# A change to a kernel

A Trainium2 kernel in raw Bass. Each change is traced through the code before it is run; then its result is given, and at the end why.

## The inputs

From the reference program:

~~~python
kernel_name = 'mk_early_fusion_d4_tok_img256_r4_1fc1f6'
~~~

The reference program's inputs, by name, type and shape:

~~~text
x: float32 [8, 3, 96, 96]
txt: float32 [8, 128, 64]
L0_tok_W: float32 [64, 768]
L0_tok_b: float32 [64]
L0_attn_in_proj_w: float32 [256, 64]
L0_attn_in_proj_b: float32 [256]
L0_attn_conv_w: float32 [128, 4]
L0_attn_conv_b: float32 [128]
L0_attn_x_proj_w: float32 [48, 128]
L0_attn_dt_proj_w: float32 [128, 16]
L0_attn_dt_proj_b: float32 [128]
L0_attn_A_log: float32 [128, 16]
L0_attn_D_ssm: float32 [128]
L0_attn_out_proj_w: float32 [64, 128]
L0_attn_out_proj_b: float32 [64]
L0_attn_ln1_g: float32 [64]
L0_attn_ln1_b: float32 [64]
L0_attn_fc1_w: float32 [256, 64]
L0_attn_fc1_b: float32 [256]
L0_attn_fc2_w: float32 [64, 256]
L0_attn_fc2_b: float32 [64]
L0_attn_ln2_g: float32 [64]
L0_attn_ln2_b: float32 [64]
L0_ffn_W1: float32 [64, 256]
L0_ffn_b1: float32 [256]
L0_ffn_Wg: float32 [256, 8]
L0_ffn_bg: float32 [8]
L0_ffn_Wd: float32 [8, 256, 64]
L0_ffn_bd: float32 [8, 64]
L1_attn_Wks: float32 [8, 64, 32]
L1_attn_Wqs: float32 [8, 64, 32]
L1_attn_Wvs: float32 [8, 64, 64]
L1_attn_Wo: float32 [8, 64, 64]
L1_ffn_hl_w: float32 [4, 16, 64]
L1_ffn_hl_b: float32 [4, 16]
L1_ffn_wq: float32 [4, 4, 16, 16]
L1_ffn_wk: float32 [4, 16, 16]
L1_ffn_wv: float32 [4, 16, 16]
L1_ffn_gate_w: float32 [4, 4, 64]
L1_ffn_gate_b: float32 [4, 4]
L1_ffn_ln_g: float32 [16]
L1_ffn_ln_b: float32 [16]
L1_ffn_fc1_w: float32 [16, 16]
L1_ffn_fc1_b: float32 [16]
L1_ffn_fc2_w: float32 [16, 16]
L1_ffn_fc2_b: float32 [16]
L1_ffn_fnorm_g: float32 [16]
L1_ffn_fnorm_b: float32 [16]
L1_ffn_fgate_w: float32 [4, 64]
L2_attn_w_qkv: float32 [1536, 64]
L2_attn_w_out: float32 [64, 512]
L2_attn_b_out: float32 [64]
L2_ffn_ln1_w: float32 [64]
L2_ffn_ln2_w: float32 [64]
L2_ffn_wq: float32 [64, 64]
L2_ffn_wk: float32 [32, 64]
L2_ffn_wv: float32 [32, 64]
L2_ffn_wo: float32 [64, 64]
L2_ffn_router_w: float32 [8, 64]
L2_ffn_w1: float32 [8, 170, 64]
L2_ffn_w2: float32 [8, 64, 170]
L2_ffn_w3: float32 [8, 170, 64]
L3_attn_Wq: float32 [64, 512]
L3_attn_bq: float32 [512]
L3_attn_Wk: float32 [64, 512]
L3_attn_bk: float32 [512]
L3_attn_Wv: float32 [64, 512]
L3_attn_bv: float32 [512]
L3_attn_Wo: float32 [512, 64]
L3_attn_bo: float32 [64]
L3_ffn_gamma: float32 [64]
L3_ffn_beta: float32 [64]
L3_ffn_Wr: float32 [64, 8]
L3_ffn_br: float32 [8]
L3_ffn_W1: float32 [8, 64, 128]
L3_ffn_b1: float32 [8, 128]
L3_ffn_W2: float32 [8, 128, 64]
L3_ffn_b2: float32 [8, 64]
~~~

## The kernel

This version passes the check below. Parts that the changes do not touch are left out, as marked.

~~~python
import math
from contextlib import ExitStack
import numpy as np
import concourse.bass as bass
from concourse import mybir
F32 = mybir.dt.float32
BF16 = mybir.dt.bfloat16
I32 = mybir.dt.int32
U32 = mybir.dt.uint32
ALU = mybir.AluOpType
ACT = mybir.ActivationFunctionType
X = mybir.AxisListType.X
# ... lines 13 to 15 left out
N_IMG = GRID * GRID
N_TXT = 128
SEQ = N_IMG + N_TXT
TP = SEQ // 2
D = 64
G = 2
U = 2 * G
COLS = G * SEQ
GROUPS = 2
PASSES = B // (G * GROUPS)
PDIM = PATCH * PATCH * IMG_C
KC = PDIM // 128
DI, NST, DTR, DCONV = 128, 16, 16, 4
# ... lines 29 to 35 left out
        self.sem, self.n = sem, 0
# ... lines 37 to 47 left out
def allocate(nc, ctx, w):
    def sb(name, shape, dt=F32):
        return ctx.enter_context(nc.sbuf_tensor(name, shape, dt))
    w.banks = ctx.enter_context(nc.psum_tensor("banks", [128, 8, BANK], F32))
# ... lines 52 to 64 left out
    w.sel_bc = sb("sel_bc", [96, 2 * NST, 128], BF16)
    w.rope_cos = sb("rope_cos", [128, SEQ])
    w.rope_sin = sb("rope_sin", [128, SEQ])
# ... lines 68 to 70 left out
    w.inT = sb("inT", [128, 2 * DI])
    w.conv_w = sb("conv_w", [DI, DCONV])
    w.conv_b = sb("conv_b", [DI, 1])
    w.xp_dtT = sb("xp_dtT", [DI, DTR])
    w.xp_bcT = sb("xp_bcT", [DI, 3, 2 * NST])
    w.dtT = sb("dtT", [DTR, DI])
    w.dt_b = sb("dt_b", [DI, 1])
    w.A = sb("A", [DI, NST])
    w.D_ssm = sb("D_ssm", [DI, 1])
    w.outT = sb("outT", [DI, D])
# ... lines 81 to 112 left out
    w.a2_M = sb("a2_M", [128, G * GROUPS, D])
# ... lines 114 to 134 left out
def load_weights(nc, d, w, loaded_p):
    with ExitStack() as ctx:
        def sb(name, shape, dt=F32):
            return ctx.enter_context(nc.sbuf_tensor(name, shape, dt))
# ... lines 139 to 148 left out
        n_xp = sb("n_xp", [DTR + 2 * NST, DI])
        n_dt = sb("n_dt", [DI, DTR])
        n_out = sb("n_out", [D, DI])
# ... lines 152 to 174 left out
        n_sel_bc = sb("n_sel_bc", [96, 2 * NST, 128])
# ... lines 176 to 179 left out
        a_pos = sb("a_pos", [DI, NST])
        zeroed, loaded_s, to_turn_in, to_narrow_in = map(sem, ("zeroed", "loaded_s", "to_turn_in", "to_narrow_in"))
# ... lines 182 to 184 left out
        image_in, tok_in, tok_turned, tok_copied, tok_ps, feat_ready, img_turned, img_ready = map(
# ... lines 186 to 301 left out
        for b in range(G * GROUPS):
# ... lines 303 to 406 left out
        def _(dve):
# ... lines 408 to 438 left out
            dve.tensor_scalar(w.inT[0:D + 1, DI:2 * DI], w.inT[0:D + 1, DI:2 * DI], 0.5, None, ALU.mult)
# ... lines 440 to 466 left out
        def _(act):
            for i in range(1, len(fours), 2):
                act.wait_ge(turned, i + 1)
                for j, (src, dst) in enumerate(fours[i]):
                    r, c = src.shape
                    ins = act.activation(dst, slot(i, j, c, r), ACT.Copy)
# ... lines 473 to 475 left out
            for dst, src in ((w.sel_bc[:, :, :], n_sel_bc[:, :, :]), (w.sel_expert[:, :], n_sel_expert[:, :]),
                             (w.maskQ[:, :], n_maskQ[:, :]), (w.ident_b[:, :], w.ident[:, 0:TP])):
                act.activation(dst, src, ACT.Copy)
# ... lines 479 to 482 left out
    eng.wait_ge(steps.sem, steps.n - back)
def normalize(dve, steps, groups, eps, var_ready, rstd_ready, base, centre=True, ready=None):
    back = len(groups) - 1
    f = groups[0][0].shape[2]
    if centre:
        for src, dst, squares, sums in groups:
            steps.did(dve.tensor_reduce(sums, src, X, ALU.add))
        for src, dst, squares, sums in groups:
            wait_back(steps, dve, back)
            steps.did(dve.scalar_tensor_tensor(out=dst, in0=wide(sums, f), scalar=1.0 / f, in1=src,
                                               op0=ALU.mult, op1=ALU.subtract, reverse1=True))
    for src, dst, squares, sums in groups:
        if centre:
            wait_back(steps, dve, back)
        x = dst if centre else src
        steps.did(dve.tensor_tensor(squares, x, x, ALU.mult))
    for src, dst, squares, sums in groups:
        wait_back(steps, dve, back)
        steps.did(dve.tensor_reduce(sums, squares, X, ALU.add))
    for i, (src, dst, squares, sums) in enumerate(groups):
        wait_back(steps, dve, back - i)
        dve.tensor_scalar(sums, sums, 1.0 / f, eps, ALU.mult, ALU.add).then_inc(var_ready, 1)
    for i, (src, dst, squares, sums) in enumerate(groups):
        dve.wait_ge(rstd_ready, base + i + 1)
        ins = dve.tensor_tensor(dst, dst if centre else src, wide(sums, f), ALU.mult)
        if ready is None:
            steps.did(ins)
        else:
            ins.then_inc(ready, 1)
def roots(pool, w, all_sums, var_ready, rstd_ready, base):
    for i, sums in enumerate(all_sums):
        pool.wait_ge(var_ready, base + i + 1)
        half = w.neg_half[0:sums.shape[0], 0:sums.shape[1]]
        pool.tensor_tensor(sums, sums, half, ALU.pow).then_inc(rstd_ready, 1)
def tiles(t, g):
    return t[:, g * U:(g + 1) * U, :]
def turn_tokens(pe, w, bank, src):
    f = src.shape[2]
    for u in range(U):
        last = pe.transpose(w.psum[bank][0:f, u * TP:(u + 1) * TP], src[:, u, :], w.ident[0:TP, 0:TP])
    return last
def tok(nc, d, w, p):
    NB = G * GROUPS
    with ExitStack() as ctx:
        text_in, placed = ctx.enter_context(nc.semaphore("text_in")), ctx.enter_context(nc.semaphore("placed"))
        block = ctx.enter_context(nc.Block())
        @block.sync
        def _(sp):
            txt = d["txt"][bass.ds(p * NB, NB)]
            sp.dma_start(w.h[N_IMG:TP, 0:2 * NB:2, :], txt[:, 0:TP - N_IMG].rearrange("b t k -> t b k")
                         ).then_inc(text_in, 16)
            sp.dma_start(w.h[:, 1:2 * NB:2, :], txt[:, TP - N_IMG:N_TXT].rearrange("b t k -> t b k")
                         ).then_inc(text_in, 16)
            sp.wait_ge(text_in, 32)
        @block.vector
        def _(dve):
            dve.tensor_copy(w.h[0:N_IMG, 0:2 * NB:2, :], w.img_tok[:, bass.ds(p * NB, NB), :]).then_inc(placed, 1)
            dve.wait_ge(placed, 1)
        return text_in, placed
def mamba(nc, d, w):
    Q = NST * GROUPS
    with ExitStack() as ctx:
        def sb(name, shape, dt=F32):
            return ctx.enter_context(nc.sbuf_tensor(name, shape, dt))
        sems = []
        def sem(name):
            sems.append(ctx.enter_context(nc.semaphore(name)))
            return sems[-1]
        NT = GROUPS * U
        squares = sb("squares", [TP, NT, D])
        sums = sb("sums", [TP, NT])
        xi_pad = sb("xi_pad", [DI, GROUPS, G, DCONV - 1 + SEQ])
        conv = sb("conv", [DI, GROUPS, G, SEQ])
        xi = sb("xi", [DI, GROUPS, COLS])
        gate = sb("gate", [DI, GROUPS, COLS])
        dt_low = sb("dt_low", [DTR, GROUPS, COLS])
        expo = sb("expo", [DI, GROUPS, COLS])
        rest = sb("rest", [DI, GROUPS, COLS])
        dt = sb("dt", [DI, GROUPS, COLS])
        dtx = sb("dtx", [DI, GROUPS, COLS])
# ... lines 563 to 569 stand in the diff
        prod = sb("prod", [DI, 3, COLS])
        y = sb("y", [DI, GROUPS, COLS])
        mix = sb("mix", [TP, NT, D])
        hid = sb("hid", [128, GROUPS, 2, COLS])
        ffn = sb("ffn", [TP, NT, D])
        v_step, a_step = Steps(sem("v_step")), Steps(sem("a_step"))
        var_ready, rstd_ready, xn_ready, turned, xT_ready = map(sem, ("var", "rstd", "xn_ready", "turned", "xT_ready"))
        xz_ps, pad_ready, gate_ready, conv_ready, xi_ready = map(sem, ("xz", "pad_ready", "gate_ready", "conv_ready", "xi_ready"))
        bcd_ps, low_ready, dt_ps, soft_ready, dt_ready, parts_ready = map(
            sem, ("bcd", "low_ready", "dt_ps", "soft_ready", "dt_ready", "parts_ready"))
        b_ps, c_ps, decay_ready, drive_ready, scanned, prod_ready, y_sum = map(
# ... lines 581 to 595 stand in the diff
            for q in range(Q):
# ... lines 597 to 603 stand in the diff
            norm_roots(2)
        @block.tensor
        def _(pe):
            for g in range(GROUPS):
                pe.wait_ge(xn_ready, g + 1)
                turn_tokens(pe, w, g, tiles(w.xn, g)).then_inc(turned, 1)
            for g in range(GROUPS):
                pe.wait_ge(xT_ready, g + 1)
                for c in range(2):
                    pe.matmul(ps[2 + 2 * g + c][:, 0:COLS], w.inT[:, c * DI:(c + 1) * DI], w.xT[:, g, :],
                              start=True, stop=True).then_inc(xz_ps, 1)
            for g in range(GROUPS):
                pe.wait_ge(xi_ready, g + 1)
                pe.matmul(ps[g][0:96, 0:COLS], w.xp_bcT[:, :, :].rearrange("p a b -> p (a b)"), xi[:, g, :],
                          start=True, stop=True)
                pe.matmul(ps[6 + g][0:DTR, 0:COLS], w.xp_dtT[:, :], xi[:, g, :], start=True, stop=True
                          ).then_inc(bcd_ps, 1)
            for g in range(GROUPS):
                pe.wait_ge(low_ready, g + 1)
# ... lines 623 to 631 stand in the diff
                    pe.wait_ge(prod_ready, q - 2)
                pe.matmul(ps[5 + q % 3][:, 0:COLS], w.sel_bc[:, NST + q // GROUPS, :], bc_parts[:, q % GROUPS, :],
                          start=True, stop=True).then_inc(c_ps, 1)
# ... lines 635 to 646 stand in the diff
                    q = t - 2
                    pe.wait_ge(prod_ready, q + 1)
                    pe.matmul(ps[q % GROUPS][:, 0:COLS], w.ident[:, :], prod[:, q % 3, :], start=(q < GROUPS),
                              stop=(q >= Q - GROUPS)).then_inc(y_sum, 1)
            for g in range(GROUPS):
                pe.wait_ge(y_ready, g + 1)
                for u in range(U):
                    o = ps[2 + g][0:TP, u * D:(u + 1) * D]
                    pe.matmul(o, w.ones_row[:, 0:TP], w.out_b[:, :], start=True, stop=False)
                    last = pe.matmul(o, y[:, g, u * TP:(u + 1) * TP], w.outT[:, :], start=False, stop=True)
                last.then_inc(mix_ps, 1)
            for g in range(GROUPS):
                pe.wait_ge(mixed, g + 1)
                turn_tokens(pe, w, 4 + g, tiles(mix, g)).then_inc(y_turned, 1)
            for g in range(GROUPS):
                pe.wait_ge(yT_ready, g + 1)
                for c in range(2):
                    pe.matmul(ps[[0, 1, 6, 7][2 * g + c]][:, 0:COLS], w.fc1T[:, c * 128:(c + 1) * 128], w.xT[:, g, :],
                              start=True, stop=True).then_inc(fc1_ps, 1)
            for g in range(GROUPS):
                pe.wait_ge(hid_ready, 2 * g + 2)
                for u in range(U):
                    o = ps[2 + g][0:TP, u * D:(u + 1) * D]
                    for c in range(2):
                        pe.matmul(o, hid[:, g, c, u * TP:(u + 1) * TP], w.fc2T[:, c, :], start=(c == 0), stop=False)
                    last = pe.matmul(o, w.ones_row[:, 0:TP], w.fc2_b[:, :], start=False, stop=True)
                last.then_inc(fc2_ps, 1)
        @block.scalar
        def _(act):
            act.preload_act_table(ACT.Tanh)
            for g in range(GROUPS):
                act.wait_ge(turned, g + 1)
                act.activation(w.xT[0:D, g, :], ps[g][0:D, 0:COLS], ACT.Copy).then_inc(xT_ready, 1)
            for g in range(GROUPS):
                act.wait_ge(xz_ps, 2 * g + 1)
                act.activation(xi_pad[:, g, :, DCONV - 1:], ps[2 + 2 * g][:, 0:COLS].rearrange("p (b t) -> p b t", b=G),
                               ACT.Copy).then_inc(pad_ready, 1)
                act.wait_ge(xz_ps, 2 * g + 2)
                act.activation(gate[:, g, :], ps[3 + 2 * g][:, 0:COLS], ACT.Tanh).then_inc(tanh_ready, 1)
            for g in range(GROUPS):
                act.wait_ge(conv_ready, g + 1)
                act.activation(xi[:, g, :], conv[:, g, :, :].rearrange("p b t -> p (b t)"), ACT.Tanh
                               ).then_inc(xt_ready, 1)
            for g in range(GROUPS):
                act.wait_ge(bcd_ps, g + 1)
                act.activation(dt_low[:, g, :], ps[6 + g][0:DTR, 0:COLS], ACT.Copy).then_inc(low_ready, 1)
            act.preload_act_table_set("natural_log_exp_and_others")
            for g in range(GROUPS):
                act.wait_ge(dt_ps, g + 1)
                a_step.did(act.activation(expo[:, g, :], ps[2 + g][:, 0:COLS], ACT.Abs, bias=w.dt_b[:, 0:1]))
                act.activation(rest[:, g, :], ps[2 + g][:, 0:COLS], ACT.Relu, bias=w.dt_b[:, 0:1]).then_inc(soft_ready, 1)
            for g in range(GROUPS):
                wait_back(a_step, act, GROUPS - 1)
                a_step.did(act.activation(expo[:, g, :], expo[:, g, :], ACT.Exp, scale=-1.0))
# ... lines 701 to 719 stand in the diff
            for g in range(GROUPS):
                for c in range(2):
                    act.wait_ge(fc1_ps, 2 * g + c + 1)
                    act.activation(hid[:, g, c, :], ps[[0, 1, 6, 7][2 * g + c]][:, 0:COLS], ACT.Gelu
                                   ).then_inc(hid_ready, 1)
            for g in range(GROUPS):
                act.wait_ge(fc2_ps, g + 1)
                act.activation(tiles(ffn, g), ps[2 + g][0:TP, 0:U * D].rearrange("p (u n) -> p u n", u=U), ACT.Gelu
                               ).then_inc(ffn_ready, 1)
        @block.vector
        def _(dve):
            def norm(src, dst, i, ready=None):
                normalize(dve, v_step, [(tiles(src, g), tiles(dst, g), tiles(squares, g), sums[:, g * U:(g + 1) * U])
                                        for g in range(GROUPS)], 1e-5, var_ready, rstd_ready, i * GROUPS,
                          ready=ready)
            def gains(gain, bias, t, did, dve):
                for g in range(GROUPS):
                    wait_back(v_step, dve, GROUPS - 1)
                    v_step.did(dve.tensor_tensor(tiles(t, g), tiles(t, g), each(gain[:, :], U), ALU.mult))
                for g in range(GROUPS):
                    wait_back(v_step, dve, GROUPS - 1 - g)
                    ins = dve.tensor_tensor(tiles(t, g), tiles(t, g), each(bias[:, :], U), ALU.add)
                    did(ins)
            norm(w.h, w.xn, 0, ready=xn_ready)
            dve.wait_ge(zero_ready, 1)
            for k in range(DCONV):
                for g in range(GROUPS):
                    shifted = xi_pad[:, g, :, k:k + SEQ]
                    if k == 0:
                        dve.wait_ge(pad_ready, g + 1)
                        v_step.did(dve.tensor_scalar(conv[:, g, :, :], shifted, w.conv_w[:, 0:1], w.conv_b[:, 0:1],
                                                     ALU.mult, ALU.add))
                        continue
                    wait_back(v_step, dve, GROUPS - 1 - (g if k == DCONV - 1 else 0))
                    ins = dve.scalar_tensor_tensor(out=conv[:, g, :, :], in0=shifted, scalar=w.conv_w[:, k:k + 1],
                                                   in1=conv[:, g, :, :], op0=ALU.mult, op1=ALU.add)
                    if k < DCONV - 1:
                        v_step.did(ins)
                    else:
                        ins.then_inc(conv_ready, 1)
            for g in range(GROUPS):
                dve.wait_ge(tanh_ready, g + 1)
                dve.scalar_tensor_tensor(out=gate[:, g, :], in0=gate[:, g, :], scalar=1.0, in1=ps[3 + 2 * g][:, 0:COLS],
                                         op0=ALU.add, op1=ALU.mult).then_inc(gate_ready, 1)
            for g in range(GROUPS):
                dve.wait_ge(xt_ready, g + 1)
                dve.scalar_tensor_tensor(out=xi[:, g, :], in0=xi[:, g, :], scalar=1.0,
                                         in1=conv[:, g, :, :].rearrange("p b t -> p (b t)"), op0=ALU.add, op1=ALU.mult
                                         ).then_inc(xi_ready, 1)
            for g in range(GROUPS):
                dve.wait_ge(bcd_ps, g + 1)
                v_step.did(dve.tensor_copy(bc_parts[:, g, :], ps[g][0:96, 0:COLS]))
            for g in range(GROUPS):
                wait_back(v_step, dve, GROUPS - 1)
                v_step.did(dve.tensor_tensor(bc_rest[:, g, :], ps[g][0:96, 0:COLS], bc_parts[:, g, :], ALU.subtract))
            for g in range(GROUPS):
                wait_back(v_step, dve, GROUPS - 1)
                v_step.did(dve.tensor_copy(bc_mid[:, g, :], bc_rest[:, g, :]))
            for g in range(GROUPS):
                wait_back(v_step, dve, GROUPS - 1 - g)
# ... lines 780 to 785 stand in the diff
            for g in range(GROUPS):
                dve.wait_ge(dt_ready, g + 1)
                dve.tensor_tensor(dtx[:, g, :], dt[:, g, :], xi[:, g, :], ALU.mult).then_inc(dtx_ready, 1)
            for q in range(Q + 2):
                if 1 <= q <= Q:
                    s = q - 1
                    dve.wait_ge(decay_ready, s + 1)
# ... lines 793 to 804 stand in the diff
                    dve.tensor_tensor(prod[:, s % 3, :], ps[5 + s % 3][:, 0:COLS],
                                      state[:, s % 3, :, :].rearrange("p b t -> p (b t)"), ALU.mult
                                      ).then_inc(prod_ready, 1)
            for g in range(GROUPS):
                dve.wait_ge(y_sum, Q - GROUPS + g + 1)
                v_step.did(dve.scalar_tensor_tensor(out=y[:, g, :], in0=xi[:, g, :], scalar=w.D_ssm[:, 0:1],
                                                    in1=ps[g][:, 0:COLS], op0=ALU.mult, op1=ALU.add))
            dve.wait_ge(gate_ready, GROUPS)
            for g in range(GROUPS):
                wait_back(v_step, dve, GROUPS - 1 - g)
                dve.tensor_tensor(y[:, g, :], y[:, g, :], gate[:, g, :], ALU.mult).then_inc(y_ready, 1)
            for g in range(GROUPS):
                dve.wait_ge(mix_ps, g + 1)
                dve.wait_ge(xn_ready, g + 1)
                v_step.did(dve.tensor_tensor(tiles(w.xn, g), tiles(w.xn, g), ps[2 + g][0:TP, 0:U * D].rearrange(
                    "p (u n) -> p u n", u=U), ALU.add))
            v_step.wait(dve)
            norm(w.xn, mix, 1)
            gains(w.m_ln1_g, w.m_ln1_b, mix, lambda ins: ins.then_inc(mixed, 1), dve)
            dve.wait_ge(mixed, GROUPS)
            for g in range(GROUPS):
                dve.wait_ge(ffn_ready, g + 1)
                v_step.did(dve.tensor_tensor(tiles(w.xn, g), tiles(mix, g), tiles(ffn, g), ALU.add))
            v_step.wait(dve)
            norm(w.xn, w.xn, 2)
            gains(w.m_ln2_g, w.m_ln2_b, w.xn, v_step.did, dve)
            v_step.wait(dve)
            for g in range(GROUPS):
                v_step.did(dve.tensor_tensor(tiles(w.h, g), tiles(w.h, g), tiles(w.xn, g), ALU.add))
            v_step.wait(dve)
        return sems
def layer_memory(nc, ctx, layer):
    sems = []
    def sb(name, shape, dt=F32):
        return ctx.enter_context(nc.sbuf_tensor(f"{layer}_{name}", shape, dt))
    def sem(*names):
        new = [ctx.enter_context(nc.semaphore(f"{layer}_{n}")) for n in names]
        sems.extend(new)
        return new if len(new) > 1 else new[0]
    return sb, sem, sems
def per_group(*tensors):
    return [tuple(t[:, g * U:(g + 1) * U] if len(t.shape) == 2 else tiles(t, g) for t in tensors)
            for g in range(GROUPS)]
def find_first(dve, steps, code, code_max, hot, at_max):
    for g in range(GROUPS):
        wait_back(steps, dve, GROUPS - 1)
        steps.did(at_max(g))
    for g in range(GROUPS):
        wait_back(steps, dve, GROUPS - 1)
        steps.did(dve.tensor_reduce(code_max[g], code[g], X, ALU.max))
    for g in range(GROUPS):
        wait_back(steps, dve, GROUPS - 1)
        steps.did(dve.tensor_tensor(hot[g], code[g], wide(code_max[g], 8), ALU.is_equal))
def combine(dve, w, steps, gates, prod, y_ps, y_read, summed, banks):
    NT = GROUPS * U
    for i in range(NT + 1):
        if i < NT:
            dve.wait_ge(y_ps, i + 1)
            if i >= 2:
                dve.wait_ge(summed, i - 1)
            dve.tensor_tensor(prod[:, i % 2, :, :], w.psum[banks[i % len(banks)]][0:TP, :].rearrange(
                "p (e n) -> p e n", e=8), wide(gates[:, i, :], D), ALU.mult).then_inc(y_read, 1)
        if i >= 1:
            dve.wait_ge(y_read, i)
            dve.tensor_reduce(w.xn[:, i - 1, :], prod[:, (i - 1) % 2, :, :].rearrange("p e n -> p n e"), X, ALU.add
                              ).then_inc(summed, 1)
    for g in range(GROUPS):
        dve.wait_ge(summed, (g + 1) * U)
        steps.did(dve.tensor_tensor(tiles(w.h, g), tiles(w.h, g), tiles(w.xn, g), ALU.add))
    steps.wait(dve)
def ffn0(nc, d, w):
    NT = GROUPS * U
    with ExitStack() as ctx:
        sb, sem, sems = layer_memory(nc, ctx, "ffn0")
        squares, sums = sb("squares", [TP, NT, D]), sb("sums", [TP, NT])
        hid = sb("hid", [128, GROUPS, 2, COLS])
        best, code_max, total = sb("best", [TP, NT]), sb("code_max", [TP, NT]), sb("total", [TP, NT])
        z, code, hot, ex = (sb(n, [TP, NT, 8]) for n in ("z", "code", "hot", "ex"))
        prod = sb("prod", [TP, 2, 8, D])
        v_step = Steps(sem("v_step"))
        var_ready, rstd_ready, xn_ready, turned, xT_ready = sem("var", "rstd", "xn_ready", "turned", "xT_ready")
        h_ps, hid_ready, logit_ps, z_ready, ex_ready, y_ps, y_read, summed = sem(
            "h_ps", "hid_ready", "logit_ps", "z_ready", "ex_ready", "y_ps", "y_read", "summed")
        block = ctx.enter_context(nc.Block())
        ps = w.psum
# ... lines 890 to 922 left out
        def _(act):
            act.preload_act_table(ACT.Gelu)
            for g in range(GROUPS):
                act.wait_ge(turned, g + 1)
                act.activation(w.xT[0:D, g, :], ps[g][0:D, 0:COLS], ACT.Copy).then_inc(xT_ready, 1)
# ... lines 928 to 935 left out
        def _(dve):
# ... lines 937 to 964 left out
            combine(dve, w, v_step, hot, prod, y_ps, y_read, summed, Y_BANKS)
        return sems
def ffn3(nc, d, w):
    NT = GROUPS * U
    with ExitStack() as ctx:
        sb, sem, sems = layer_memory(nc, ctx, "ffn3")
# ... lines 971 to 974 left out
        prod = sb("prod", [TP, 2, 8, D])
# ... lines 976 to 980 left out
        ps = w.psum
# ... lines 982 to 1029 left out
        def _(dve):
# ... lines 1031 to 1060 left out
            combine(dve, w, v_step, hot, prod, y_ps, y_read, summed, Y_BANKS)
# ... lines 1062 to 1084 left out
def attn1(nc, d, w):
    NT, NB = GROUPS * U, G * GROUPS
    W3 = 3 * TP
    with ExitStack() as ctx:
        sb, sem, sems = layer_memory(nc, ctx, "attn1")
# ... lines 1090 to 1095 left out
        prod = sb("prod", [TP, 2, 8, D])
# ... lines 1097 to 1102 left out
        ps = w.psum
# ... lines 1104 to 1109 left out
        def _(pe):
# ... lines 1111 to 1127 left out
            def scores(b):
                g, at = b // G, (b % G) * SEQ
                if b:
                    pe.wait_ge(probs_ready, 4 * b)
                for c in range(2):
                    for r in range(4):
                        rows = slice(32 * r, 32 * r + 32)
                        k, q = feat[rows, g, c, at:at + SEQ], feat[rows, g, 2 + c, at:at + SEQ]
                        o = ps[r][0:TP, c * W3:(c + 1) * W3]
                        pe.matmul(o[:, 0:SEQ], k[:, 0:TP], q, start=True, stop=True)
                        last = pe.matmul(o[:, SEQ:W3], k[:, TP:SEQ], q[:, TP:SEQ], start=True, stop=True)
# ... lines 1139 to 1144 left out
            for b in range(NB):
# ... lines 1146 to 1148 left out
                for t in range(2):
                    if b:
                        pe.wait_ge(o_read, 2 * (b - 1) + t + 1)
                    for hd in range(8):
# ... lines 1153 to 1155 left out
                        if t:
                            last = pe.matmul(o, pr[:, SEQ:W3], vals[:, 2 * b + 1, hd, :], start=False, stop=True)
                    last.then_inc(o_ps, 1)
        @block.scalar
        def _(act):
            act.preload_act_table(ACT.Exp)
            for g in range(GROUPS):
                act.wait_ge(turned, g + 1)
                act.activation(w.xT[0:D, g, :], ps[g][0:D, 0:COLS], ACT.Copy).then_inc(xT_ready, 1)
            for g in range(GROUPS):
# ... lines 1166 to 1173 left out
                for u in range(U):
                    i = g * U + u
                    act.wait_ge(v_ps, i + 1)
                    act.activation(vals[:, i, :, 0:D], ps[6 + i % 2][0:TP, :].rearrange("p (h n) -> p h n", h=8),
                                   ACT.Copy).then_inc(v_ready, 1)
        @block.vector
        def _(dve):
# ... lines 1181 to 1193 left out
            def finish(b):
# ... lines 1195 to 1202 left out
                for t in range(2):
# ... lines 1204 to 1208 left out
                    dve.tensor_tensor(prod[:, t, :, :].rearrange("p (c h) n -> p c h n", c=2), both[:, :, :, 0:D],
                                      scale, ALU.mult).then_inc(o_read, 1)
                for t in range(2):
                    dve.wait_ge(o_read, 2 * b + t + 1)
                    dve.tensor_reduce(w.xn[:, 2 * b + t, :], prod[:, t, :, :].rearrange("p h n -> p n h"), X, ALU.add
# ... lines 1214 to 1224 left out
def attn2(nc, d, w):
    NT, NB = GROUPS * U, G * GROUPS
    with ExitStack() as ctx:
        sb, sem, sems = layer_memory(nc, ctx, "attn2")
# ... lines 1229 to 1243 left out
        ps = w.psum
# ... lines 1245 to 1255 left out
        def _(pe):
# ... lines 1257 to 1289 left out
            for b in range(NB):
                pe.wait_ge(m_ready, b + 1)
                for t in range(2):
                    at = (b % G) * SEQ + t * TP
                    last = pe.matmul(ps[BANKS[b]][0:TP, 320 + t * D:320 + (t + 1) * D], w.xT[:, b // G, at:at + TP],
# ... lines 1295 to 1297 left out
        def _(act):
            for g in range(GROUPS):
                act.wait_ge(turned, g + 1)
                act.activation(w.xT[0:D, g, :], ps[6 + g][0:D, 0:COLS], ACT.Copy).then_inc(xT_ready, 1)
            for i in range(NT):
# ... lines 1303 to 1308 left out
                act.activation(keys[:, i, :], ps[2 * (i % 3)][0:TP, :], ACT.Copy).then_inc(k_ready, 1)
            act.wait_ge(zeroed, 1)
            for b in range(NB):
                act.wait_ge(dots_ps, b + 1)
                for half in range(2):
                    at = slice(half * D, half * D + D)
                    last = act.activation(dots[at, b, :, at], ps[BANKS[b]][at, :].rearrange(
                        "p (c n) -> p c n", c=4)[:, :, at], ACT.Copy)
                last.then_inc(dots_ready, 1)
            for b in range(NB):
                act.wait_ge(m_ps, b + 1)
                act.activation(w.a2_M[0:D, b, :], ps[BANKS[b]][0:D, 256:256 + D], ACT.Copy, scale=1.0 / SEQ
# ... lines 1321 to 1352 left out
class Softmax:
# ... lines 1354 to 1362 left out
    def memory(self, sb, tiles):
# ... lines 1364 to 1366 left out
        self.oT = sb("oT", [128, 2, 2 * SEQ])
# ... lines 1368 to 1374 left out
    def pe_scores(self, pe, h, transposed):
        W3 = self.W3
        for k in range(2):
            tile, at = self.tile_of(h, k), self.at_of(h, k)
            for part in range(2):
                for r in range(4):
                    rows = slice(32 * r, 32 * r + 32)
                    q, key = self.qT[rows, tile, at:at + SEQ], self.kT[rows, tile, at:at + SEQ]
                    o = self.w.psum[self.s_bank(2 * h + r // 2) + r % 2][0:TP, k * W3:(k + 1) * W3]
                    if transposed and part == 0:
                        last = pe.matmul(o[:, 0:SEQ], key[:, 0:TP], q, start=True, stop=True)
                    elif transposed:
                        last = pe.matmul(o[:, SEQ:W3], key[:, TP:SEQ], q[:, TP:SEQ], start=True, stop=True)
                    elif part == 0:
                        pe.matmul(o[:, 0:TP], q[:, 0:TP], key[:, 0:TP], start=(k == 0), stop=False)
                    else:
                        pe.matmul(o[:, TP:W3], q[:, TP:SEQ], key, start=False, stop=False)
# ... lines 1392 to 1457 left out
    def pe_values(self, pe, h):
# ... lines 1459 to 1463 left out
        bank = self.w.psum[self.o_bank(h)]
        for s in range(2):
            i = 2 * h + s
            pe.wait_ge(self.masked, i + 1)
            for t in range(2):
                for k in range(2):
                    for j in range(2):
                        group = 32 * (2 * k + j)
                        pr = self.probs[:, i % 4, j, k * W3:(k + 1) * W3]
                        last = pe.matmul(bank[group:group + 32, s * SEQ + t * TP:(s + 1) * SEQ], self.v_of(h, t, j, k),
                                         pr[:, t * SEQ:(SEQ, W3)[t]], start=(t == 0), stop=(t == 1))
        last.then_inc(self.o_ps, 1)
    def pe_turn_values(self, pe, h):
        pe.wait_ge(self.oT_ready, h + 1)
        for t in range(2):
            for s in range(2):
                at = 128 * (2 * t + s)
                last = pe.transpose(self.w.psum[self.o_bank(h)][0:TP, at:at + 128],
                                    self.oT[:, h % 2, s * SEQ + t * TP:s * SEQ + (t + 1) * TP], self.w.ident[:, :])
        last.then_inc(self.o_turned, 1)
    def act_weights(self, act):
        def copy_values(h):
# ... lines 1486 to 1488 left out
            act.activation(self.oT[:, h % 2, :], self.w.psum[self.o_bank(h)][:, 0:2 * SEQ], ACT.Copy
# ... lines 1490 to 1513 left out
def ffn1(nc, d, w):
    NT, NB = GROUPS * U, G * GROUPS
    R = U * 4
    with ExitStack() as ctx:
        sb, sem, sems = layer_memory(nc, ctx, "ffn1")
# ... lines 1519 to 1540 left out
        def batch_of(h):
            return h // 4 * G + h % 2
        def pair_of(h):
            return h // 2 % 2
        sm = Softmax(w, NB * 2, 2, 2, lambda h, k: h // 4 * 4 + 2 * pair_of(h) + k, lambda h, k: h % 2 * SEQ,
# ... lines 1546 to 1549 left out
        ps = w.psum
        def tok_ps(bank, n=D):
# ... lines 1552 to 1636 left out
        def _(act):
            act.preload_act_table(ACT.Exp)
            for g in range(GROUPS):
                act.wait_ge(turned, g + 1)
                act.activation(w.xT[0:D, g, :], ps[g][0:D, 0:COLS], ACT.Copy).then_inc(xT_ready, 1)
            for g in range(GROUPS):
                act.wait_ge(sx_ps, g + 1)
                act.activation(sxT[0:D, g, :], ps[2 + g][0:D, 0:COLS], ACT.Copy).then_inc(sxT_ready, 1)
            for g in range(GROUPS):
                act.wait_ge(v_ps, g + 1)
                act.wait_ge(ones_ready, 1)
                act.activation(vals[:, g * U:(g + 1) * U, :, 0:16], ps[7][0:TP, 0:U * D].rearrange(
                    "p (u n k) -> p u n k", u=U, n=4), ACT.Copy).then_inc(v_ready, 1)
# ... lines 1650 to 1654 left out
            for g in range(GROUPS):
                for c in range(2):
                    act.wait_ge(ov_turned, 2 * g + c + 1)
                    act.activation(ovT[:, c, g, :], ps[2 * g + c][:, 0:COLS], ACT.Copy).then_inc(ovT_ready, 1)
# ... lines 1659 to 1661 left out
            for i in range(3):
                for g in range(GROUPS):
                    act.wait_ge(t_ps, i * GROUPS + g + 1)
                    act.activation(w.xT[0:D, g, :], ps[g][0:D, 0:COLS], ACT.Copy).then_inc(t_ready, 1)
# ... lines 1666 to 1669 left out
        def _(dve):
# ... lines 1671 to 1727 left out
            for g in range(GROUPS):
                wait_back(v_step, dve, GROUPS - 1)
                both = tiles(mixed, g).rearrange("p (b t) n -> p b (t n)", t=2)
                v_step.did(dve.tensor_tensor(both, both, each(w.resid[:, :, :, :].rearrange("p t n k -> p (t n k)"), G),
# ... lines 1732 to 1784 left out
def ffn2(nc, d, w):
    NT, NC = GROUPS * U, len(CHUNKS2)
    with ExitStack() as ctx:
        sb, sem, sems = layer_memory(nc, ctx, "ffn2")
# ... lines 1789 to 1810 left out
        sm = Softmax(w, GROUPS, 1, 1, lambda h, k: h, lambda h, k: k * SEQ, lambda h, k: (0, 2 * k),
# ... lines 1812 to 1814 left out
        ps = w.psum
        def tok_ps(bank, n=D):
# ... lines 1817 to 1900 left out
        def _(act):
            def turn(i):
                for g in range(GROUPS):
                    act.wait_ge(turned, i * GROUPS + g + 1)
                    act.activation(w.xT[0:D, g, :], ps[6 + g][0:D, 0:COLS], ACT.Copy).then_inc(xT_ready, 1)
            act.preload_act_table(ACT.Exp)
            turn(0)
            for g in range(GROUPS):
                act.wait_ge(v_ps, g + 1)
                act.wait_ge(ones_ready, 1)
                act.activation(vals[:, g * U:(g + 1) * U, :, 0:16], ps[4 + g][0:TP, 0:U * 32].rearrange(
                    "p (u n k) -> p u n k", u=U, n=2), ACT.Copy).then_inc(v_ready, 1)
# ... lines 1913 to 1927 left out
        def _(dve):
# ... lines 1929 to 1934 left out
            for g in range(GROUPS):
                for j, (part, table) in enumerate(((by_cos, w.rope_cos), (by_sin, w.rope_sin))):
                    dve.wait_ge(qk_ps, 2 * g + j + 1)
                    both = w.banks[:, 2 * j:2 * j + 2, 0:COLS].rearrange("p c (b t) -> p c b t", b=G)
                    turns = table[:, :].unsqueeze(1).unsqueeze(1).broadcast_to([128, 2, G, SEQ])
                    dve.tensor_tensor(part[:, g, :, :].rearrange("p c (b t) -> p c b t", b=G), both, turns, ALU.mult
# ... lines 1941 to 2031 left out
def attn3(nc, d, w):
# ... lines 2033 to 2040 left out
    with ExitStack() as ctx:
        sb, sem, sems = layer_memory(nc, ctx, "attn3")
# ... lines 2043 to 2045 left out
        step = [2, 2, SEQ]
# ... lines 2047 to 2057 left out
        s_ps, mag_ready, low_ready, frac_ready, three_ready, above_ready, held_ready, filtered, peak_ready, shift_ready = sem(
            "s_ps", "mag_ready", "low_ready", "frac_ready", "three_ready", "above_ready", "held_ready", "filtered", "peak_ready", "shift_ready")
        exp_ready, recip_ready, z_ready, turns_ready, rest_ready, square_ready, damp_ready = sem(
            "exp_ready", "recip_ready", "z_ready", "turns_ready", "rest_ready", "square_ready", "damp_ready")
        sin_ready, cos_ready, prod_ready, sum_ready, a_ready, aT_ps, aT_ready, used, o_read = sem(
            "sin_ready", "cos_ready", "prod_ready", "sum_ready", "a_ready", "aT_ps", "aT_ready", "used", "o_read")
        block = ctx.enter_context(nc.Block())
        ps = w.psum
        def scores_of(j):
            b = 2 * (j % 2)
            return w.banks[0:TP, b:b + 2, 0:2 * SEQ].rearrange("p a (c n) -> p a c n", c=2)
# ... lines 2069 to 2073 left out
        def _(pool):
# ... lines 2075 to 2085 left out
            def product(j):
# ... lines 2087 to 2089 left out
                pool.tensor_tensor(flat(damp, i), flat(frac, i), flat(damp, i), ALU.mult).then_inc(prod_ready, 1)
# ... lines 2091 to 2109 left out
        def _(pe):
# ... lines 2111 to 2157 left out
            def scores(j):
# ... lines 2159 to 2161 left out
                at, keys = (tile % U) * TP, (tile % U) // 2 * SEQ
                for par in range(2):
                    rows = slice(64 * par, 64 * par + 64)
                    for c in range(2):
                        last = pe.matmul(ps[2 * (j % 2) + par][0:TP, c * SEQ:(c + 1) * SEQ],
                                         qf[rows, g, 2 * pair + c, at:at + TP],
                                         kf[rows, g, 2 * pair + c, keys:keys + SEQ], start=True, stop=True)
# ... lines 2169 to 2193 left out
        def _(act):
            for g in range(GROUPS):
                act.wait_ge(turned, g + 1)
                act.activation(w.xT[0:D, g, :], ps[g][0:D, 0:COLS], ACT.Copy).then_inc(xT_ready, 1)
            def keys(i):
                act.wait_ge(k_ps, i + 1)
                act.activation(kf[:, i // 4, i % 4, :], ps[q_bank(i) + 1][:, 0:COLS], ACT.Copy).then_inc(k_ready, 1)
            def values(i):
                act.wait_ge(v_ps, i + 1)
                act.activation(vals[:, i, :], ps[6 + i % 2][0:TP, :], ACT.Copy, scale=1.0 / TURN).then_inc(v_ready, 1)
# ... lines 2204 to 2232 left out
            def copy_turned(j):
# ... lines 2234 to 2236 left out
                act.activation(aT[:, j % 2, :, :], w.banks[0:TP, 4:6, 0:4 * TP], ACT.Copy).then_inc(aT_ready, 1)
# ... lines 2238 to 2269 left out
        def _(dve):
# ... lines 2271 to 2280 left out
            def stage(j, s):
# ... lines 2282 to 2285 left out
                if s == 0:
                    dve.wait_ge(mag_ready, j + 1)
                    dve.tensor_scalar(lo, y, 1.0 / 3.0, MAGIC, ALU.mult, ALU.add).then_inc(low_ready, 1)
                elif s == 1:
                    dve.wait_ge(low_ready, j + 1)
# ... lines 2291 to 2312 left out
                elif s == 7:
                    dve.wait_ge(recip_ready, j + 1)
                    dve.scalar_tensor_tensor(out=heads, in0=heads, scalar=TURN, in1=wide(total[:, i, :], SEQ),
# ... lines 2316 to 2324 left out
            def sum_up(j):
                i = j % STEPS
                dve.wait_ge(prod_ready, j + 1)
# ... lines 2328 to 2391 left out
def store(nc, w, p, out, stored):
    NB = G * GROUPS
# ... lines 2394 to 2403 left out
def constants():
    t = np.arange(TP)
    seen = (t[:, None] <= t[None, :])
    sel_bc = np.zeros((96, 2 * NST, 128), np.float32)
    for part in range(3):
        for n in range(2 * NST):
            sel_bc[32 * part + n, n, :] = 1.0
# ... lines 2411 to 2416 left out
    freqs = np.outer(np.arange(SEQ, dtype=np.float32), inv_freq)
    emb = np.concatenate([freqs, freqs], axis=-1)
    cos, sin = np.zeros((128, SEQ), np.float32), np.zeros((128, SEQ), np.float32)
# ... lines 2420 to 2428 left out
    return {
# ... lines 2430 to 2433 left out
        "c_sel_bc": sel_bc, "c_sel_expert": sel_expert,
# ... lines 2435 to 2437 left out
def kernel(**inputs):
# ... lines 2439 to 2446 left out
    out = nc.dram_tensor("out_dram", (B, SEQ, D), F32, kind="ExternalOutput").ap()
# ... lines 2448 to 2450 left out
~~~

## The check

Each version is built for the chip and then run in the instruction-level simulator with its race detector on. The run must end, and the outputs must be finite and agree with the reference within bounds. A version can fail by a data race, a semaphore race, a deadlock, NaN or inf, wrong values, a read of memory that it has not written, or a refusal by the build. The simulator fills memory that was never written with NaN and refuses most reads of bytes that still belong to an earlier tile. The race detector takes semaphore waits and drains, with what follows from them, as order. Queue order serves between TensorE's matmuls and transposes, except in the row-tile case below; on another engine it does not order a compute instruction's write after an earlier compute instruction's read, whatever the distance. It also counts as data races, when nothing orders them, two engines on one PSUM bank and 32-partition quadrant, reads included; two matmuls from different row tiles of one tiling mode into one bank and quadrant; and two Pool instructions in which different Q7 cores both read or both write the same 16 partitions, the cores being counted from each operand's start partition. A wait on an engine's compute instruction covers its earlier compute instructions. Most reads of SBUF or PSUM bytes last written under another tensor's name are refused, padding included.

## Change 1, to the kernel above

~~~diff
--- before.py
+++ after.py
@@ -563,7 +563,6 @@
         bc_parts = sb("bc_parts", [96, GROUPS, COLS], BF16)
         bc_rest = sb("bc_rest", [96, GROUPS, COLS])
         bc_mid = sb("bc_mid", [96, GROUPS, COLS], BF16)
-        decay = sb("decay", [DI, 4, G, SEQ])
         spread_b = sb("spread_b", [DI, 3, COLS])
         drive = sb("drive", [DI, 3, G, SEQ])
         state = sb("state", [DI, 3, G, SEQ])
@@ -581,15 +580,14 @@
             sem, ("b_ps", "c_ps", "decay_ready", "drive_ready", "scanned", "prod_ready", "y_sum"))
         y_ready, mix_ps, mixed, y_turned, yT_ready, fc1_ps, hid_ready, fc2_ps, ffn_ready = map(
             sem, ("y_ready", "mix_ps", "mixed", "y_turned", "yT_ready", "fc1_ps", "hid_ready", "fc2_ps", "ffn_ready"))
-        zero_ready, tanh_ready, xt_ready, dtx_ready, b_ready = map(
-            sem, ("zero_ready", "tanh_ready", "xt_ready", "dtx_ready", "b_ready"))
+        zero_ready, tanh_ready, xt_ready, dtx_ready, b_ready, first_ready = map(
+            sem, ("zero_ready", "tanh_ready", "xt_ready", "dtx_ready", "b_ready", "first_ready"))
         block = ctx.enter_context(nc.Block())
         ps = w.psum
         @block.gpsimd
         def _(pool):
             pool.memset(xi_pad[:, :, :, 0:DCONV - 1], 0.0).then_inc(zero_ready, 1)
-            pool.memset(decay[:, :, :, 0:1], 0.0).then_inc(zero_ready, 1)
-            pool.wait_ge(zero_ready, 2)
+            pool.wait_ge(zero_ready, 1)
             def norm_roots(i):
                 roots(pool, w, [sums[:, g * U:(g + 1) * U] for g in range(GROUPS)], var_ready, rstd_ready, i * GROUPS)
             norm_roots(0)
@@ -597,7 +595,7 @@
                 pool.wait_ge(dtx_ready, q % GROUPS + 1 if q < GROUPS else GROUPS)
                 pool.wait_ge(b_ready, q + 1)
                 if q >= 3:
-                    pool.wait_ge(scanned, G * (q - 2))
+                    pool.wait_ge(scanned, q - 2)
                 pool.tensor_tensor(drive[:, q % 3, :, :].rearrange("p b t -> p (b t)"), spread_b[:, q % 3, :],
                                    dtx[:, q % GROUPS, :], ALU.mult).then_inc(drive_ready, 1)
             norm_roots(1)
@@ -623,9 +621,9 @@
                 pe.matmul(ps[2 + g][:, 0:COLS], w.dtT[:, :], dt_low[:, g, :], start=True, stop=True
                           ).then_inc(dt_ps, 1)
             def product_b(q):
-                if q >= 3:
-                    pe.wait_ge(b_ready, q - 2)
-                pe.matmul(ps[2 + q % 3][:, 0:COLS], w.sel_bc[:, q // GROUPS, :], bc_parts[:, q % GROUPS, :],
+                if q >= 2:
+                    pe.wait_ge(b_ready, q - 1)
+                pe.matmul(ps[2 + q % 2][:, 0:COLS], w.sel_bc[:, q // GROUPS, :], bc_parts[:, q % GROUPS, :],
                           start=True, stop=True).then_inc(b_ps, 1)
             def product_c(q):
                 if q >= 3:
@@ -635,12 +633,12 @@
             pe.wait_ge(parts_ready, GROUPS)
             pe.wait_ge(gate_ready, GROUPS)
             pe.wait_ge(soft_ready, 2 * GROUPS)
-            for q in range(3):
+            for q in range(2):
                 product_b(q)
             product_c(0)
             for t in range(Q + 2):
-                if t + 3 < Q:
-                    product_b(t + 3)
+                if t + 2 < Q:
+                    product_b(t + 2)
                 if t + 1 < Q:
                     product_c(t + 1)
                 if t >= 2:
@@ -701,19 +699,19 @@
             for g in range(GROUPS):
                 wait_back(a_step, act, GROUPS - 1 - g)
                 act.activation(expo[:, g, :], expo[:, g, :], ACT.Ln, bias=1.0).then_inc(soft_ready, 1)
-            act.wait_ge(zero_ready, 2)
+            act.wait_ge(first_ready, 2)
             for q in range(Q):
                 n, g = q // GROUPS, q % GROUPS
                 if q < GROUPS:
                     act.wait_ge(dt_ready, g + 1)
-                if q >= 4:
-                    act.wait_ge(scanned, G * (q - 3))
-                act.activation(decay[:, q % 4, :, 1:], dt[:, g, :].rearrange("p (b t) -> p b t", b=G)[:, :, 1:],
+                if q >= 2:
+                    act.wait_ge(scanned, q - 1)
+                act.activation(ps[6 + q % 2][:, 0:COLS].rearrange("p (b t) -> p b t", b=G)[:, :, 1:], dt[:, g, :].rearrange("p (b t) -> p b t", b=G)[:, :, 1:],
                                ACT.Exp, scale=w.A[:, n:n + 1]).then_inc(decay_ready, 1)
                 act.wait_ge(b_ps, q + 1)
                 if q >= 3:
                     act.wait_ge(drive_ready, q - 2)
-                act.activation(spread_b[:, q % 3, :], ps[2 + q % 3][:, 0:COLS], ACT.Copy).then_inc(b_ready, 1)
+                act.activation(spread_b[:, q % 3, :], ps[2 + q % 2][:, 0:COLS], ACT.Copy).then_inc(b_ready, 1)
             for g in range(GROUPS):
                 act.wait_ge(y_turned, g + 1)
                 act.activation(w.xT[0:D, g, :], ps[4 + g][0:D, 0:COLS], ACT.Copy).then_inc(yT_ready, 1)
@@ -780,6 +778,9 @@
                 dve.tensor_copy(bc_parts[32:64, g, :], bc_mid[32:64, g, :])
                 dve.tensor_tensor(bc_parts[64:96, g, :], bc_rest[64:96, g, :], bc_mid[64:96, g, :], ALU.subtract
                                   ).then_inc(parts_ready, 1)
+            dve.wait_ge(low_ready, GROUPS)
+            for i in range(2):
+                dve.memset(ps[6 + i][:, 0:COLS:SEQ], 0.0).then_inc(first_ready, 1)
             dve.wait_ge(soft_ready, 2 * GROUPS)
             for g in range(GROUPS):
                 dve.tensor_tensor(dt[:, g, :], expo[:, g, :], rest[:, g, :], ALU.add).then_inc(dt_ready, 1)
@@ -793,12 +794,12 @@
                     dve.wait_ge(drive_ready, s + 1)
                     if s >= 3:
                         dve.wait_ge(prod_ready, s - 2)
-                    for b in range(G):
-                        dve.tensor_tensor_scan(state[:, s % 3, b, :], decay[:, s % 4, b, :], drive[:, s % 3, b, :],
-                                               0.0, ALU.mult, ALU.add).then_inc(scanned, 1)
+                    dve.tensor_tensor_scan(state[:, s % 3, :, :].rearrange("p b t -> p (b t)"), ps[6 + s % 2][:, 0:COLS],
+                                           drive[:, s % 3, :, :].rearrange("p b t -> p (b t)"), 0.0, ALU.mult, ALU.add
+                                           ).then_inc(scanned, 1)
                 if q >= 2:
                     s = q - 2
-                    dve.wait_ge(scanned, G * (s + 1))
+                    dve.wait_ge(scanned, s + 1)
                     dve.wait_ge(c_ps, s + 1)
                     if s >= 3:
                         dve.wait_ge(y_sum, s - 2)
~~~

### Trace

1. The diff, hunk by hunk.
- Hunk 1 removes the SBUF tensor `decay` [DI, 4, G, SEQ].
- Hunk 2 adds semaphore `first_ready`, drops the Pool memset of `decay`, and lowers the Pool wait on `zero_ready` from 2 to 1.
- Hunk 3 changes the Pool drive wait from `G * (q - 2)` to `q - 2` on `scanned`.
- Hunk 4 moves `product_b` from banks 2 to 4 (`2 + q % 3`) to banks 2 and 3 (`2 + q % 2`), with the wait `b_ready >= q - 1`.
- Hunk 5 primes two B products instead of three, and the loop issues `product_b(t + 2)`.
- Hunk 6 makes ScalarE wait for `first_ready` 2, write the decay into `ps[6 + q % 2]` at columns 1: of each batch, wait for `scanned` at `q - 1`, and read B from `ps[2 + q % 2]`.
- Hunk 7 adds two VectorE memsets, on banks 6 and 7, at columns `0:COLS:SEQ`.
- Hunk 8 replaces G scans per step by one scan over COLS with PSUM input `ps[6 + s % 2]`, and changes the `scanned` counts accordingly.

2. Sizes. `w.banks` is [128, 8, BANK]. The construction of `w.psum` is left out, but `w.banks[0:TP, 4:6, ...]` and `ps[...]` are used side by side as bank views. COLS is G * SEQ, two batches. `normalize` and the attention code put COLS columns in one bank everywhere, so each `ps[k][:, 0:COLS]` stays in bank k, all four quadrants.

3. Are the new operands legal? ScalarE may write PSUM with a 4-byte dtype, and `banks` is F32. The Trainium skill's PSUM page says that a VectorE instruction may take at most one tensor input from PSUM. The scan takes `ps[6 + s % 2]` from PSUM and `drive` from SBUF, so one. The memset writes F32 at a stride of SEQ elements, aligned. No GpSimd instruction touches PSUM. The operands are fine.

4. Is the merged scan still correct per batch? Its decay at column 0 and column SEQ is meant to be 0.0, so state at column SEQ becomes 0 * previous + drive, which resets the second batch. ScalarE writes only `[:, :, 1:]`, so the zeros survive every trip provided nothing else writes those columns. That proviso has to be tested against every other user of banks 6 and 7.

5. Is the memset ordered after earlier users of banks 6 and 7? `ps[6 + g][0:DTR, 0:COLS]` is written by TensorE (`bcd_ps`) and read by ScalarE into `dt_low`, with `low_ready`. The added `dve.wait_ge(low_ready, GROUPS)` precedes both memsets, so reads of both banks are over. ScalarE then waits for `first_ready` 2 before its first decay. Closed.

6. Semaphore counts. `scanned` now rises once per scan. Scan s gives s + 1.
- Pool at q = 3 waits for 1, scan 0, the last reader of drive slot 0.
- ScalarE at q = 2 waits for 1, scan 0, the last reader of bank 6 as decay.
- VectorE at s = 0 waits for 1 before `prod`.
- At the last q = 31 ScalarE waits for 30, scan 29, the same bank 7.
These agree. `zero_ready` reaches 1, which both the Pool and `dve.wait_ge(zero_ready, 1)` need. `first_ready` reaches 2.

7. `product_b` with two banks: at q = 2 it waits for `b_ready` 1, the ScalarE copy of bank 2. ScalarE reads `ps[2 + q % 2]` after `b_ps >= q + 1`. Writer and reader use the same bank. Closed.

8. Can the loop stall? TensorE at t waits for `b_ready >= t + 1`. ScalarE reaches that after decay(t), which needs scan t - 2. VectorE reaches scan t - 2 after prod t - 4, which needs `c_ps >= t - 3`; `product_c(t - 4)` was issued long before. prod t - 4 also needs `y_sum >= t - 6`, issued by TensorE at trip t - 5. No cycle appears.

9. Who else uses banks 6 and 7 during the loop? `product_c`, whose matmul stands unchanged: `pe.matmul(ps[5 + q % 3][:, 0:COLS], w.sel_bc[:, NST + q // GROUPS, :], ...)`. For q = 0, 1, 2 that is banks 5, 6, 7. The reader is unchanged too: `dve.tensor_tensor(prod[:, s % 3, :, :]...` in effect reads `ps[5 + s % 3][:, 0:COLS]`. So the C products share banks 6 and 7 with the decay. Bank 4, freed by hunk 4, is not taken by anything in the loop.

10. The quotation of the prod line in step 9 is corrected: the printed line is `dve.tensor_tensor(prod[:, s % 3, :], ps[5 + s % 3][:, 0:COLS],`. The bank finding is the same.

11. Do waits nevertheless keep the two uses apart? First trips:
- TensorE issues B(0), B(1), C(0) to bank 5. At t = 0, `product_b(2)` waits for `b_ready` 1. ScalarE raises that after decay(0), which wrote bank 6.
- TensorE then issues `product_c(1)` to bank 6 over columns 0:COLS with `start=True`. `product_c` waits on `prod_ready` only for q >= 3, so C(1) waits for no scan.
- VectorE runs scan(0) reading bank 6 after `decay_ready` 1 and `drive_ready` 1. Drive(0) itself comes after `b_ready` 1, the same event that releases C(1). Neither waits on `c_ps` 2.
So the TensorE write of bank 6 and the VectorE read of bank 6 are unordered, on the same bytes and quadrants.

12. Next trips: C(2) to bank 7 at t = 1 follows `b_ready` 2 and so decay(1), but scan(1) on bank 7 is not ordered with it. ScalarE's decay(2) to bank 6 waits for scan(0), with no order against C(1) in bank 6, nor against prod(1) reading C(1) there. At a middle trip q = 7, C(7) goes to bank 6, decay(6) and decay(8) also to bank 6, with waits on `prod_ready` 5 and `scanned` 7 that do not separate them. The PSUM page says that any two of these engines on one bank and quadrant collide without arbitration, so waits are required.

13. Values would suffer as well: C(1) covers columns 0 and SEQ of bank 6, so the zeros of step 4 are lost and decay is replaced by C. That comes after the unordered pair.

14. After the loop, fc1 uses banks 0, 1, 6, 7 behind `yT_ready`, which follows all scans and prods. Nothing is wrong there.

15. Ranking: the unordered C(1) write against scan(0) read in bank 6 is present on every schedule and is met at the very first step. The overwritten zero columns and decays would give wrong values later. No build refusal, stall or semaphore fault was found. The forecast is a data race on PSUM banks 6 and 7.

Verdict before the run: it fails with a data race (chance of passing: 3 in 100).

### Result

The version failed with a data race.

~~~text
PsumBankConflict: PSUM bank conflict (core 0): DVE READ(banks) and the earlier PE WRITE(banks) both use PSUM bank 6, partitions 0-31, and nothing orders them: the earlier instruction is PE instruction #171 and engine DVE is only synchronized with PE instructions through #167.
Prior Instruction I-906 :  PE Matmult out=[dt.float32@banks_set+3072:[[4096, 128], [1, 328]]] in=[dt.bfloat16@bc_parts_set+328:[[656, 96], [1, 328]], dt.bfloat16@sel_bc_set+2048:[[4096, 96], [1, 128]]] start_tensor_calc=True stop_tensor_calc=True tile_size=(128, 128) tile_position=(0, 0)  update:S[c_ps]++1
Current Instruction I-1439 : DVE TensorScalarPtr wait:S[drive_ready]>=1 out=[dt.float32@state_set:[[984, 128], [1, 328]]] in=[dt.float32@banks_set+3072:[[4096, 128], [1, 328]], 0, dt.float32@drive_set:[[984, 128], [1, 328]]] op0=AluOpType.mult reverse0=False op1=AluOpType.add reverse1=False apply_transpose=False is_tensor_scalar_addr=False is_scalar_tensor_tensor=True is_tensor_tensor_scan=True negate_second_output=False  update:S[scanned]++1
~~~

## Trying a fix

Step 11 found it. I-906 is `product_c(1)`: `banks_set+3072` is bank 6, `bc_parts_set+328` gives q = 1. I-1439 is scan 0, reading that bank while VectorE is synchronized only through PE #167, not #171. C needs banks 4 and 5, at depth two.

~~~diff
--- before.py
+++ after.py
@@ -627,7 +627,7 @@
                           start=True, stop=True).then_inc(b_ps, 1)
             def product_c(q):
-                if q >= 3:
-                    pe.wait_ge(prod_ready, q - 2)
-                pe.matmul(ps[5 + q % 3][:, 0:COLS], w.sel_bc[:, NST + q // GROUPS, :], bc_parts[:, q % GROUPS, :],
+                if q >= 2:
+                    pe.wait_ge(prod_ready, q - 1)
+                pe.matmul(ps[4 + q % 2][:, 0:COLS], w.sel_bc[:, NST + q // GROUPS, :], bc_parts[:, q % GROUPS, :],
                           start=True, stop=True).then_inc(c_ps, 1)
             pe.wait_ge(parts_ready, GROUPS)
@@ -804,5 +804,5 @@
                     if s >= 3:
                         dve.wait_ge(y_sum, s - 2)
-                    dve.tensor_tensor(prod[:, s % 3, :], ps[5 + s % 3][:, 0:COLS],
+                    dve.tensor_tensor(prod[:, s % 3, :], ps[4 + s % 2][:, 0:COLS],
                                       state[:, s % 3, :, :].rearrange("p b t -> p (b t)"), ALU.mult
                                       ).then_inc(prod_ready, 1)
~~~

The loop's banks become disjoint: sums 0 and 1, B 2 and 3, C 4 and 5, decay 6 and 7. C(q) waits for prod(q - 2), its bank's last reader. The tighter wait risks a stall, but at trip t prod(t - 1) needs only B(t), C(t - 1) and sum(t - 4), all issued by trip t - 2. `gate_ready` closes the earlier reads of banks 4 and 5. A hidden fault in the merged scan remains possible but looks unlikely. Chance of passing: 92 in 100.

The patched version passed the check.

The run confirms, in the simulator and not on a chip, that moving C and its reader to banks 4 and 5 leaves the merged scan and the PSUM decay passing. It cures the fault and keeps the change; C's rotation drops from three banks to two. The forecast's "needs only B(t), C(t - 1) and sum(t - 4)" is true of TensorE's matmuls alone: scan(t), which comes first on VectorE, also waits for `decay_ready` and `drive_ready` at t + 1.

## Why change 1 failed

The deciding rule, from the check and the Trainium skill's PSUM page, is that two engines must be ordered on one PSUM bank and quadrant. Before the change the decay stood in SBUF, so C had its banks to itself in the loop.

A chip would be harmed: the PSUM page gives a collision error and wrong data for overlapping accesses, and C(1) destroys the zero columns in any case. No chip run is shown.

The trace in hindsight. The verdict was right, and steps 9 and 11 decided it. Two details are false beside the quotation in step 9, which step 10 corrects. Step 2 cites `normalize`, whose printed code names no bank and no COLS; the one-bank claim does not need it, since the message shows 328 columns and bank 6 at offset 3072, so 512 to a bank. Step 12 says that decay(2) has no order against prod(1), but VectorE runs scan 2, which waits for `decay_ready` 3, before prod(1), so decay(2) comes first.

Step 12's "do not separate them" holds for the two waits it names, but omits that `product_b(8)` waits for `b_ready` 7, which puts decay(6) before C(7); scan 6 and decay(8) remain unordered with C(7). Step 13's loss of the zero columns follows from the code and was not seen in a run; the patched version lacks it, since C leaves banks 6 and 7. The patched version keeps the merged scan, the memsets and the counts, and so supports steps 3 to 7 in the simulator. Step 8 follows only the `b_ready` wait of TensorE's trip and leaves out its waits on `prod_ready`, in `product_c` and before the sum; with the tighter C wait the loop also ran to its end.

To carry over. When a change moves a buffer into PSUM banks, list every bank that the other instructions of the same loop still use, unchanged ones included, and look for waits that order every two accesses by different engines to one bank and quadrant.
